# A change to a kernel

A Trainium2 kernel in Tile for eight cores. Each change is traced through the code before it is run; then its result is given, and at the end why.

## The inputs

From the reference program:

~~~python
kernel_name = 'mk_conv_preact_d2_conv_nhwc256_f8c1e7'
~~~

The reference program's inputs, by name, type and shape, before any split over the cores:

~~~text
x: bfloat16 [1, 128, 256, 256]
L0_conv_ln_w: bfloat16 [128, 256, 256]
L0_conv_ln_b: bfloat16 [128, 256, 256]
L0_conv_wq: bfloat16 [256, 128]
L0_conv_wk: bfloat16 [256, 128]
L0_conv_wv: bfloat16 [256, 128]
L0_conv_wb: bfloat16 [4, 128]
L0_conv_wg_w: bfloat16 [256, 128]
L0_conv_wg_b: bfloat16 [256]
L0_conv_wrep_w: bfloat16 [128, 256]
L0_conv_wrep_b: bfloat16 [128]
L1_conv_nonbatched_bias: bfloat16 [1, 8, 256, 256]
L1_conv_Wq: bfloat16 [256, 256]
L1_conv_Wk: bfloat16 [256, 256]
L1_conv_Wv: bfloat16 [256, 256]
L1_conv_Wg: bfloat16 [256, 256]
L1_conv_gating_bias: bfloat16 [256]
L1_conv_Wo: bfloat16 [256, 256]
L1_conv_bo: bfloat16 [256]
~~~

## The kernel

This version passes the check below. Parts that the changes do not touch are left out, as marked.

~~~python
import concourse.bass as bass
import concourse.tile as tile
from concourse import mybir
from concourse.libnrt import ArmIdentity
from concourse.masks import make_identity
from concourse.kernels.custom_comms.mesh import (
    tile_mesh_allgather_device,
    tile_mesh_alltoall_device,
)
from concourse.kernels.custom_comms.operand import get_peer_info
dt = mybir.dt
ACT = mybir.ActivationFunctionType
ALU = mybir.AluOpType
AX = mybir.AxisListType
NB_MAX = 48.0
BIAS_MAX = 30.0
REC_MAX = 1e18
REC_MIN = 1e-33
BF, FH, F32, FR = dt.bfloat16, dt.float16, dt.float32, dt.float32r
GROUPS = [list(range(8))]
CORE3 = ("core_a", "core_b", "hbm")
ROWS = 32
CH = 16
def input_shard_spec():
    return {
        "x": (None, None, CORE3, None),
        "L0_conv_ln_w": (None, CORE3, None),
        "L0_conv_ln_b": (None, CORE3, None),
    }
def kernel(tc, ins, outs):
    nc = tc.nc
    out = outs[0]
    PE, DVE, SC, POOL = nc.tensor, nc.vector, nc.scalar, nc.gpsimd
    stage = nc.dram_tensor("gather_stage", [8, CH, 256, 256], BF)
    with tc.sbuf_pool(name="const", bufs=1) as cp:
        id_b = cp.tile([128, 128], BF, name="id_b")
        id_h = cp.tile([128, 128], FH, name="id_h")
        ones_b = cp.tile([128, 128], BF, name="ones_b")
        ones_n = cp.tile([128, 128], BF, name="ones_n")
        POOL.memset(ones_n[:], 2.0**-18)
        DVE.memset(ones_b[:], 1.0)
        make_identity(nc, id_b[:])
        make_identity(nc, id_h[:])
        shift = cp.tile([128, 1], F32, name="shift")
        DVE.memset(shift[:], -20.0)
        shift1 = cp.tile([128, 1], F32, name="shift1")
        DVE.memset(shift1[:], 20.0)
        w1 = {n: cp.tile([128, 2, 256], BF, name="w1_" + n) for n in ("q", "k", "v", "g", "o")}
        nbT = cp.tile([128, 8, 2, 256], BF, name="nbT")
        gb1 = cp.tile([128, 2], F32, name="gb1")
        bo1 = cp.tile([128, 2], F32, name="bo1")
        bn2 = cp.tile([128, 2, 8, 6], F32, name="bn2")
        recs = cp.tile([128, 2 * ROWS, 4], F32, name="recs")
        lw = cp.tile([128, ROWS, 256], BF, name="lw", tag="A")
        raw1 = cp.tile([128, 13, 2, 256], BF, name="raw1")
        gbr = cp.tile([128, 4], BF, name="gbr")
        blk = cp.tile([128, 128], F32, name="blk")
# ... lines 58 to 63 left out
        Mp = [cp.tile([128, 2, 4, 32], BF, name=f"Mp{a}") for a in range(4)]
        for m in Mp:
            POOL.memset(m[:], 0.0)
        dummy = cp.tile([128, 2], F32, name="dummy")
        rmax = cp.tile([128, 2], F32, name="rmax")
        nbmax = cp.tile([128, 9], F32, name="nbmax")
        doubts = cp.tile([128, 4], F32, name="doubts")
        flag = cp.tile([128, 1], mybir.dt.int32, name="flag")
        ones_f = cp.tile([128, 128], F32, name="ones_f")
# ... lines 73 to 77 left out
        ):
            def bank(shape, dtype=F32, name="m"):
                return ps.tile(shape, dtype, name=name, tag="m", bufs=4)
            def pair_bank(shape, name="S"):
                return ps.tile(shape, F32, name=name, tag="S", bufs=2)
            x = lp.tile([128, ROWS, 256], BF, name="x")
            lb = lp.tile([128, ROWS, 256], BF, name="lb", tag="B")
            with tc.manual_schedule(engines={mybir.EngineType.SP}):
# ... lines 86 to 90 left out
                wqT = lp.tile([128, 256], FH, name="wqT")
                wkT = lp.tile([128, 256], FH, name="wkT")
                wgT = lp.tile([128, 256], FH, name="wgT")
                wvT = lp.tile([128, 256], FH, name="wvT")
                wbT = lp.tile([128, 4], FH, name="wbT")
                wrT = lp.tile([128, 2, 128], BF, name="wrT")
# ... lines 97 to 100 left out
                raw["wr"] = lp.tile([128, 256], BF, name="raw_wr")
                gb0 = lp.tile([128, 2], BF, name="gb0")
                gb0h = lp.tile([128, 2], F32, name="gb0h")
                rb0 = lp.tile([128, 128], BF, name="rb0")
                acc = [bank([128, 512], name=f"acc{a}") for a in range(2)]
                for t in range(16):
                    sq = wp.tile([128, 512], BF, name="sq", bufs=3)
                    xc = x[:, 2 * t : 2 * t + 2].rearrange("p r j -> p (r j)")
                    if t % 2:
                        SC.activation(sq[:], xc, ACT.Square)
                    else:
                        DVE.tensor_tensor(sq[:], xc, xc, ALU.mult)
                    PE.matmul(acc[0][:], ones_n[:], xc, start=t == 0, stop=t == 15)
                    PE.matmul(acc[1][:], ones_n[:], sq[:], start=t == 0, stop=t == 15)
                st = lp.tile([128, 64], F32, name="st")
# ... lines 116 to 122 left out
                stall = lp.tile([128, 8, 64], F32, name="stall", tag="ga")
                tile_mesh_allgather_device(tc, stall[:], st[:], "R p f -> S p R f", replica_groups=GROUPS)
                DVE.tensor_copy(lb[:, 16:24, :8], stall[:, :, :8])
                raw["wb"] = lp.tile([4, 128], BF, name="raw_wb")
# ... lines 127 to 129 left out
                for n in ("wv", "wg_w", "wq", "wk"):
                    raw[n] = lp.tile([128, 2, 128], BF, name="raw_" + n)
# ... lines 132 to 143 left out
            tot = lp.tile([128, 64], F32, name="tot")
            DVE.tensor_reduce(tot[:], stall[:].rearrange("p r f -> p f r"), AX.X, ALU.add)
            mean, ex2 = tot[:, :32], tot[:, 32:]
            var = lp.tile([128, 32], F32, name="var")
            u = lp.tile([128, 32], F32, name="u")
            ratio = lp.tile([128, 32], F32, name="ratio")
            lnv = lp.tile([128, 1], F32, name="lnv")
            ma = lp.tile([128, 32], F32, name="ma")
# ... lines 152 to 159 left out
            sd, u = u, lp.tile([128, 32], F32, name="u2")
            DVE.reciprocal(u[:], sd[:])
            DVE.scalar_tensor_tensor(ma[:], mean, -1.0, u[:], ALU.mult, ALU.mult)
            xl = lp.tile([128, ROWS * 256], FH, name="xl")
            xl3 = xl[:].rearrange("p (r j) -> p r j", j=256)
            tn = lp.tile([128, ROWS, 256], F32, name="tn", tag="V0")
            bloc = lp.tile([128, 2, 4, ROWS], FH, name="bloc")
            pbias = [bank([128, ROWS, 4], name="pbias") for _ in range(2)]
            wrp = lp.tile([128, 4, 64], BF, name="wrp")
            def centre(g):
                js = slice(8 * g, 8 * g + 8)
                if g < 16:
                    SC.activation(
                        tn[:, :, js], x[:, :, js], ACT.Identity, bias=ma[:, g : g + 1], scale=u[:, g : g + 1]
                    )
                else:
                    DVE.tensor_scalar(
                        tn[:, :, js], x[:, :, js], mean[:, g : g + 1], u[:, g : g + 1], ALU.subtract, ALU.mult
                    )
            def affine(j0, j1, op):
                js = slice(j0, j1)
                if j0 >= 160:
                    if op == 0:
                        POOL.tensor_tensor(tn[:, :, js], tn[:, :, js], lw[:, :, js], ALU.mult)
                    else:
                        for rs in (slice(16, 32), slice(0, 16)):
                            POOL.tensor_tensor(xl3[:, rs, js], tn[:, rs, js], lb[:, rs, js], ALU.add)
                elif op == 0:
                    DVE.tensor_tensor(xl3[:, :, js], tn[:, :, js], lw[:, :, js], ALU.mult)
                else:
                    for rs in (slice(16, 32), slice(0, 16)):
                        DVE.tensor_tensor(xl3[:, rs, js], xl3[:, rs, js], lb[:, rs, js], ALU.add)
            def warm_up(j0):
                for t in range(4):
                    wb = bank([128, 512], name="warm1")
                    PE.matmul(wb[:], id_h[:], xl3[:, 8 * t : 8 * t + 8, j0 : j0 + 64], start=True, stop=True)
            def weights():
                for n, dst, sc in (("wq", wqT, 0.125), ("wk", wkT, 1.0), ("wv", wvT, 1.0), ("wg_w", wgT, 1.0)):
                    pt = bank([128, 256], BF)
                    for t in range(2):
                        PE.transpose(pt[:, t * 128 : t * 128 + 128], raw[n][:, t], id_b[:])
                    SC.activation(dst[:], pt[:], ACT.Copy, scale=sc)
            def weights_out():
                DVE.tensor_scalar(gb0h[:], gb0[:], 0.5, None, ALU.mult)
                DVE.tensor_copy(wrp[:], raw["wr"][:].rearrange("o (c h) -> o h c", h=4))
                pt = bank([128, 2, 128], BF)
                for t in range(2):
                    PE.transpose(pt[:, t], wrp[:, 2 * t : 2 * t + 2].rearrange("o h c -> o (h c)"), id_b[:])
                DVE.tensor_copy(wrT[:], pt[:])
            def pair_bias(jt):
                for r in range(ROWS):
                    k0 = 256 * r + 128 * jt
                    PE.matmul(pbias[jt][:, r], xl[:, k0 : k0 + 128], wbT[:], start=True, stop=True)
                DVE.tensor_copy(bloc[:, jt], pbias[jt][:].rearrange("p r h -> p h r"))
            def values(r, how):
                n = 2 if how == "two" else 1
                if n == 2:
                    pv = pair_bank([128, 2, 2, 256], name="pv")[:]
                else:
                    pv = bank([128, 1, 2, 256], name="pv1")[:]
                for q in range(n):
                    for jt in range(2):
                        k0 = 256 * (r + q) + 128 * jt
                        PE.matmul(pv[:, q, jt], xl[:, k0 : k0 + 128], wvT[:], start=True, stop=True)
                dst = vx[:, r : r + n, :, :, :64].rearrange("p q t h c -> p (q t) h c")
                src = pv.rearrange("p q t (h c) -> p (q t) h c", h=4)
                if how == "dve":
                    DVE.tensor_copy(dst, src)
                else:
                    SC.copy(dst, src)
            EVERY = {
                mybir.EngineType.PE, mybir.EngineType.Activation, mybir.EngineType.DVE, mybir.EngineType.Pool,
            }
            with tc.manual_schedule(engines=EVERY):
                for g in range(26):
                    centre(g + 20 if g < 6 else g - 6)
                for g in range(26, 32):
                    centre(g)
# ... lines 238 to 247 left out
                affine(128, 160, 1)
                SC.activation(dummy[:], u[:, :2], ACT.Exp, scale=0.0)
                pt = bank([128, 4], BF)
                PE.transpose(pt[:], raw["wb"][:], id_b[:4, :4])
                SC.copy(wbT[:], pt[:])
                weights()
                warm_up(0)
                pair_bias(0)
                pair_bias(1)
                vx = lp.tile([128, ROWS, 2, 4, 65], FH, name="vx", tag="V0")
                POOL.memset(vx[:, :, :, :, 64:65], 2.0)
                ball = lp.tile([128, 8, 256], FH, name="ball", tag="ga")
# ... lines 260 to 262 left out
            def prepare(k):
                if k < 5:
                    pt = bank([128, 2, 2, 128], BF)
                    for jt in range(2):
                        for t in range(2):
                            PE.transpose(pt[:, jt, t], raw1[:, 8 + k, t, 128 * jt : 128 * jt + 128], id_b[:])
                    SC.copy(w1["qkvgo"[k]][:], pt[:].rearrange("p j t e -> p j (t e)"))
                elif k < 13:
                    h = k - 5
# ... lines 272 to 277 left out
                    if h % 4:
                        SC.activation(nbT[:, h], pt[:], ACT.Exp)
                    else:
                        SC.copy(nbT[:, h], pt[:])
            top = lp.tile([128, 2], F32, name="top")
            DVE.tensor_reduce(
                top[:, 1:2], bloc[:].rearrange("p t h r -> p (t h r)"), AX.X, ALU.max, apply_absolute_value=True
            )
            DVE.tensor_scalar(doubts[:, 1:2], top[:, 1:2], BIAS_MAX, None, ALU.is_gt)
            DVE.tensor_scalar(gb1[:], gbr[:, :2], 0.5, None, ALU.mult)
            DVE.tensor_copy(bo1[:], gbr[:, 2:])
            biasT = lp.tile([128, 2, 256], FH, name="biasT")
            biasE = lp.tile([128, 4, 2, 256], BF, name="biasE")
            def expand(h):
                src = ball[:].rearrange("p R (t h r) -> p h t R r", t=2, h=4)[:, h]
                if h == 0:
                    DVE.tensor_copy(biasT[:].rearrange("p t (R r) -> p t R r", R=8), src)
                else:
                    SC.activation(biasE[:, h].rearrange("p t (R r) -> p t R r", R=8), src, ACT.Exp)
            x1 = cp.tile([128, 2, 8, 2, CH, 16], FH, name="x1", tag="A")
            N0 = 2 * ROWS
            qs, ks, gts, Ps, os_, ogs = {}, {}, {}, {}, {}, {}
            qk = lp.tile([128, 2, 2, 2, 512], FR, name="qk", tag="B")
            Xs = []
            def swap(h):
                if h == 0:
                    Xs.append(cp.tile([128, 2, 8, 2, CH, 16], FH, name="X", tag="X"))
                X = Xs[0]
                tile_mesh_alltoall_device(
                    tc,
                    X[:, h].rearrange("p s j c i -> p s (j c i)"),
                    x1[:, h].rearrange("p s j c i -> p s (j c i)"),
                    replica_groups=GROUPS,
                )
            def gate(rr, g):
                if g == 0:
                    gts[rr] = wp.tile([128, 2, 512], FH, name="gT", bufs=6)
                pg = bank([128, 512], name="pg")
                PE.matmul(
                    pg[:], wgT[:, 128 * g : 128 * g + 128], xl[:, 512 * rr : 512 * rr + 512], start=True, stop=True
                )
                SC.activation(gts[rr][:, g], pg[:], ACT.Tanh, bias=gb0h[:, g : g + 1], scale=0.5)
            def project(rr, part):
                if part == 0:
# ... lines 322 to 329 left out
                if part % 2:
                    SC.copy(dst[:, g], pq[:])
                else:
                    DVE.tensor_copy(dst[:, g], pq[:])
            def scores(u):
                r, g = u // 2, u % 2
                qT, kT, c0 = qs[r // 2], ks[r // 2], 256 * (r % 2)
                S = pair_bank([128, 2, 2, 256])
                if g == 0:
                    PE.matmul(S[:, 0], id_h[:], biasT[:], start=True, stop=False)
                for kt in range(2):
                    for b in range(2):
                        pp = slice(64 * b, 64 * b + 64)
                        PE.matmul(
                            S[:, b, kt],
                            kT[pp, g, c0 + 128 * kt : c0 + 128 * kt + 128],
                            qT[pp, g, c0 : c0 + 256],
                            start=b + g > 0,
                            stop=b + g > 0 or kt == 1,
                        )
                Ps[u] = wp.tile([128, 2, 2, 256], BF, name="P", bufs=4)
                SC.activation(Ps[u][:], S[:], ACT.Exp, bias=shift[:])
            def scale(u):
                POOL.tensor_tensor(Ps[u][:, 1], Ps[u][:, 1], biasE[:, 2 * (u % 2) + 1], ALU.mult)
                if u % 2 == 1:
                    DVE.tensor_tensor(Ps[u][:, 0], Ps[u][:, 0], biasE[:, 2], ALU.mult)
            def average(u):
                r, g = u // 2, u % 2
                P = Ps.pop(u)
                if g == 0:
                    os_[r] = wp.tile([128, 2, 4, 64], FH, name="o")
                O = bank([128, 2, 2, 65], name="O")
                for qt in range(2):
                    for b in range(2):
                        for kt in range(2):
                            PE.matmul(
                                O[:, qt, b],
                                P[:, b, kt, 128 * qt : 128 * qt + 128],
                                vx[:, r, kt, 2 * g + b],
                                start=kt == 0,
                                stop=kt == 1,
                            )
                rec = recs[:, u].rearrange("p (t b) -> p t b", t=2)
                DVE.reciprocal(rec, O[:, :, :, 64])
                return O
            def divide(u, O):
                r, g = u // 2, u % 2
                rec = recs[:, u].rearrange("p (t b) -> p t b", t=2)
                DVE.tensor_tensor(
                    os_[r][:, :, 2 * g : 2 * g + 2],
                    O[:, :, :, :64],
                    rec.unsqueeze(3).to_broadcast([128, 2, 2, 64]),
                    ALU.mult,
                )
            def turn(r):
                o = os_.pop(r)
                oT = bank([128, 2, 256], FH, name="oT")
                for g in range(2):
                    for qt in range(2):
                        PE.transpose(
                            oT[:, g, 128 * qt : 128 * qt + 128],
                            o[:, qt, 2 * g : 2 * g + 2].rearrange("p h c -> p (h c)"),
                            id_h[:],
                        )
                ogs[r] = wp.tile([128, 2, 256], FH, name="og")
# ... lines 395 to 397 left out
            def finish_row(r):
                og = ogs.pop(r)
                y = bank([128, 2, 128], name="y")
                for jt in range(2):
                    js = slice(128 * jt, 128 * jt + 128)
                    PE.matmul(y[:, jt], og[:, 0, js], wrT[:, 0], start=True, stop=False)
                    PE.matmul(y[:, jt], og[:, 1, js], wrT[:, 1], start=False, stop=False)
                    PE.matmul(y[:, jt], x[:, r, js], id_b[:], start=False, stop=True)
                DVE.tensor_tensor(
                    x1[:, r // 16, :, :, :, r % 16].rearrange("p s t c -> p t s c"),
# ... lines 408 to 414 left out
            ALL = {
                mybir.EngineType.PE, mybir.EngineType.Activation, mybir.EngineType.DVE, mybir.EngineType.Pool,
            }
            with tc.manual_schedule(engines=ALL):
# ... lines 419 to 428 left out
                    gate(0, g)
                values(8, "two")
                for r in (10, 11):
                    values(r, "dve")
                for g in range(2):
                    gate(1, g)
                expand(0)
                scores(0)
                expand(1)
                scale(0)
                expand(3)
                expand(2)
                for u in range(N0 + 4):
                    if u + 1 < N0:
                        scores(u + 1)
                    if 0 <= u - 1 < N0:
                        O = average(u - 1)
                    if u // 4 + 1 < ROWS // 2:
# ... lines 447 to 477 left out
        ):
            def bank(shape, dtype=F32, name="m"):
                return ps.tile(shape, dtype, name=name, tag="m", bufs=4)
            mvx = lp.tile([128, 5], F32, name="mvx")
            mv = mvx[:, :4].rearrange("p (a b) -> p a b", a=2)
            DVE.tensor_reduce(mvx[:, 4:5], doubts[:, 1:4], AX.X, ALU.add)
            tmp = lp.tile([128, 2], F32, name="tmp")
# ... lines 485 to 488 left out
            mva = lp.tile([128, 8, 5], F32, name="mva")
# ... lines 490 to 493 left out
            X = Xs[0]
            ms = lp.tile([128, 5], F32, name="ms")
# ... lines 496 to 498 left out
            gs = lp.tile([128, 2, 2], F32, name="gs")
            DVE.tensor_copy(gs[:], pst[:])
            rj = lp.tile([128, 2], F32, name="rj")
# ... lines 502 to 507 left out
            SC.activation(rj[:], rj[:], ACT.Sqrt)
            SC.activation(dummy[:], rj[:], ACT.Exp, scale=0.0)
            sd, rj = rj, lp.tile([128, 2], F32, name="rj2")
            DVE.reciprocal(rj[:], sd[:])
            V = lp.tile([128, CH, 2, 8, 33], FH, name="V")
            POOL.memset(V[:, :, :, :, 32:33], 2.0)
            xn = lp.tile([128, 2, CH, 256], FH, name="xn")
            def normalise(c0, c1):
                for jt in range(2):
                    for h in range(2):
                        DVE.tensor_scalar(
                            xn[:, jt, c0:c1].rearrange("p c (s h i) -> p h s c i", s=8, h=2)[:, h],
                            X[:, h, :, jt, c0:c1],
                            gs[:, jt, 0:1],
                            rj[:, jt : jt + 1],
                            ALU.subtract,
                            ALU.mult,
                        )
            widen = lp.tile([128, 2, 128], FH, name="widen")
            offset = lp.tile([128, 2, 128], F32, name="offset")
            row = lp.tile([128, 256], F32, name="row")
            def residual():
                for jt in range(2):
                    POOL.tensor_scalar(widen[:, jt], id_h[:], sd[:, jt : jt + 1], None, ALU.mult)
                    POOL.tensor_scalar(
                        offset[:, jt], ones_f[:], gs[:, jt, 0:1], bo1[:, jt : jt + 1], ALU.mult, ALU.add
                    )
                    POOL.tensor_tensor(ident[:, jt], ones_f[:], id_h[:], ALU.mult)
            def residual_row():
                pr = bank([128, 256], name="pr")
                for jt in range(2):
                    PE.matmul(
                        pr[:, 128 * jt : 128 * jt + 128], offset[:, jt], ident[:, jt], start=True, stop=True
                    )
                SC.copy(row[:], pr[:])
            ident = lp.tile([128, 2, 128], F32, name="ident")
            with tc.collective(replica_groups=GROUPS, shared_outs=[stage[:]], sems=8, alternate_barrier_sems=True) as cc:
# ... lines 545 to 563 left out
                def arms():
                    for arm in tc.SwitchCoreId([mybir.EngineType.Pool], n=128):
                        rank = arm.logical % 8
                        yield arm, rank, arm.logical - rank
                def send(c, ot):
                    for arm, rank, base in arms():
                        if c == 0:
                            cc.wait_entry_barrier(synchronizes=[stage[:]])
                        if rank:
# ... lines 573 to 580 left out
                            )
                        else:
                            nc.gpsimd.dma_start(out[0, c].rearrange("(t p) j -> p t j", p=128), ot[:])
                def collect(b):
# ... lines 585 to 597 left out
                N1 = 4 * CH
                qs, ks, gs_, Mss, Ps, Os, os_, ogs, recs1 = {}, {}, {}, {}, {}, {}, {}, {}, {}
                def where(n):
                    return n // 4, (n // 2) % 2, n % 2
                def project(c2, part):
                    if part == 0:
                        qs[c2] = wp.tile([128, 2, 2, 256], FR, name="qT1", bufs=3)
                        ks[c2] = wp.tile([128, 2, 2, 256], FR, name="kT1", bufs=3)
                        gs_[c2] = wp.tile([128, 2, 2, 256], FH, name="gT1", bufs=3)
                    if part < 6:
# ... lines 608 to 619 left out
                        if n == "q":
                            SC.activation(d, pq[:], ACT.Copy, scale=32.0**-0.5)
                        elif n == "k":
                            SC.copy(d, pq[:])
                        else:
                            SC.activation(d, pq[:], ACT.Tanh, bias=gb1[:, e : e + 1], scale=0.5)
                    else:
                        c = 2 * c2 + part - 6
                        pv = bank([128, 2, 256], name="pv")
                        for it in range(2):
                            for jt in range(2):
# ... lines 631 to 636 left out
                                )
                        SC.copy(V[:, c, :, :, :32], pv[:].rearrange("p t (h d) -> p t h d", h=8))
                def scores(n1, n2):
                    two = n2 is not None and 0 <= n2 < N1
                    one = n1 is not None and n1 < N1
                    S1, S2 = [None] * 2, [None] * 2
                    if two:
                        c, g, hp = where(n2)
                        for b in range(2):
                            S2[b] = ps.tile([128, 2, 256], F32, name="S2", tag="S2", bufs=2)
                            if b + hp == 0:
                                PE.matmul(S2[b][:], id_b[:], nbT[:, 4 * g + 2 * hp + b], start=True, stop=False)
                        Ms = Mss[n2 // 2]
                        for b in range(2):
                            pp = slice(32 * (2 * hp + b), 32 * (2 * hp + b) + 32)
                            PE.matmul(
                                S2[b][:],
                                ones_b[pp, :],
                                Ms[pp].unsqueeze(1).to_broadcast([32, 2, 256]),
                                start=b + hp > 0,
                                stop=False,
                                tile_position=(32 * (2 * hp + b), 0),
                            )
                    if one:
                        for b in range(2):
                            S1[b] = ps.tile([128, 2, 256], F32, name="S1", tag="S1", bufs=2)
                    for t in range(2):
# ... lines 664 to 675 left out
                        if two:
                            c, g, hp = where(n2)
                            for b in range(2):
                                pp = slice(32 * (2 * hp + b), 32 * (2 * hp + b) + 32)
                                PE.matmul(
                                    S2[b][:, t],
                                    ks[c // 2][pp, g, c % 2, 128 * t : 128 * t + 128],
                                    qs[c // 2][pp, g, c % 2],
                                    start=False,
                                    stop=t == 1,
                                    tile_position=(32 * (2 * hp + b), 0),
                                )
                    if two:
                        P = Ps[n2] = wp.tile([128, 2, 2, 256], BF, name="P1", bufs=5)
                        SC.activation(P[:, 1], S2[1][:], ACT.Exp, bias=shift1[:])
                        POOL.tensor_tensor(P[:, 1], P[:, 1], nbT[:, 4 * g + 2 * hp + 1], ALU.mult)
                        if hp:
                            SC.activation(P[:, 0], S2[0][:], ACT.Exp, bias=shift1[:])
                        else:
                            SC.activation(P[:, 0], S2[0][:], ACT.Exp)
                    if one:
                        c, g, hp = where(n1)
                        m = Mp[(n1 // 2) % 4]
                        for b in range(2):
                            DVE.tensor_reduce(m[:, :, 2 * hp + b, 0], S1[b][:], AX.X, ALU.max, negate=True)
                def scale(n):
                    c, g, hp = where(n)
                    if hp:
                        POOL.tensor_tensor(Ps[n][:, 0], Ps[n][:, 0], nbT[:, 4 * g + 2], ALU.mult)
                def turn_max(G):
                    MT = bank([128, 256], BF, name="MT")
                    m = Mp[G % 4]
                    for qt in range(2):
                        PE.transpose(
                            MT[:, 128 * qt : 128 * qt + 128], m[:, qt].rearrange("p h e -> p (h e)"), id_b[:]
                        )
                    Mss[G] = wp.tile([128, 256], BF, name="Ms")
                    SC.copy(Mss[G][:], MT[:])
                def average(n):
                    c, g, hp = where(n)
                    P = Ps.pop(n)
                    if g == 0 and hp == 0:
                        os_[c] = wp.tile([128, 2, 256], FH, name="o1")
                    if hp == 0:
                        Os[n // 2] = bank([128, 2, 4, 33], name="O")
                    O = Os[n // 2]
                    for qt in range(2):
                        for b in range(2):
                            for kt in range(2):
                                PE.matmul(
                                    O[:, qt, 2 * hp + b],
                                    P[:, b, kt, 128 * qt : 128 * qt + 128],
                                    V[:, c, kt, 4 * g + 2 * hp + b],
                                    start=kt == 0,
                                    stop=kt == 1,
                                )
                    if hp == 1:
                        rec = wp.tile([128, 2, 4], F32, name="rec1")
                        DVE.reciprocal(rec[:], O[:, :, :, 32])
                        recs1[n // 2] = rec
                def divide(n):
                    c, g, hp = where(n)
                    if hp == 1:
                        O, rec = Os.pop(n // 2), recs1.pop(n // 2)
                        DVE.tensor_tensor(
                            os_[c][:, :, 128 * g : 128 * g + 128].rearrange("p t (h d) -> p t h d", h=4),
                            O[:, :, :, :32],
                            rec[:].unsqueeze(3).to_broadcast([128, 2, 4, 32]),
                            ALU.mult,
                        )
                def turn(c):
                    o = os_.pop(c)
                    oT = bank([128, 2, 256], FH, name="oT")
                    for g in range(2):
                        for qt in range(2):
                            PE.transpose(
                                oT[:, g, 128 * qt : 128 * qt + 128], o[:, qt, 128 * g : 128 * g + 128], id_h[:]
                            )
                    ogs[c] = wp.tile([128, 2, 256], FH, name="og1")
                    DVE.scalar_tensor_tensor(ogs[c][:], gs_[c // 2][:, :, c % 2], 1.0, oT[:], ALU.add, ALU.mult)
                def finish_channel(c):
                    og = ogs.pop(c)
                    ot = wp.tile([128, 2, 256], BF, name="ot", bufs=3)
                    y = bank([128, 2, 256], name="y")
                    for it in range(2):
                        isl = slice(128 * it, 128 * it + 128)
                        PE.matmul(y[:, it], og[:, 0, isl], w1["o"][:, 0], start=True, stop=False)
                        PE.matmul(y[:, it], og[:, 1, isl], w1["o"][:, 1], start=False, stop=False)
                        for jt in range(2):
                            PE.matmul(
                                y[:, it, 128 * jt : 128 * jt + 128],
                                xn[:, jt, c, isl],
                                widen[:, jt],
                                start=False,
                                stop=jt == 1,
                            )
# ... lines 772 to 814 left out
def exact(tc, ins, out):
    nc = tc.nc
    PE, DVE, SC, POOL = nc.tensor, nc.vector, nc.scalar, nc.gpsimd
    stage = nc.dram_tensor("gather_exact", [8, 8, 128, 1024], BF)
    with tc.sbuf_pool(name="x_const", bufs=1) as cp:
        id_b = cp.tile([128, 128], BF, name="id_b")
        id_h = cp.tile([128, 128], FH, name="id_h")
        ones_b = cp.tile([128, 128], BF, name="ones_b")
        make_identity(nc, id_b[:])
        make_identity(nc, id_h[:])
        DVE.memset(ones_b[:], 1.0)
        w1 = {n: cp.tile([128, 2, 256], BF, name="w1_" + n) for n in ("q", "k", "v", "g", "o")}
        Mp = [cp.tile([128, 2, 4, 32], BF, name=f"Mp{a}") for a in range(4)]
        for m in Mp:
            POOL.memset(m[:], 0.0)
        gb1 = cp.tile([128, 2], F32, name="gb1")
        bo1 = cp.tile([128, 256], BF, name="bo1")
        x1 = cp.tile([128, 8, 2, CH, ROWS], FH, name="x1")
        bn2 = cp.tile([128, 2, 8, 6], F32, name="bn2")
# ... lines 834 to 837 left out
        ):
            def bank(shape, dtype=F32, name="m"):
                return ps.tile(shape, dtype, name=name, tag="m", bufs=4)
            def pair_bank(shape, name="S"):
                return ps.tile(shape, F32, name=name, tag="S", bufs=2)
            x = lp.tile([128, ROWS, 256], BF, name="x")
            for t in range(4):
                nc.sync.dma_start(x[:, 8 * t : 8 * t + 8], ins["x"][0, :, 8 * t : 8 * t + 8])
            wqT = lp.tile([128, 256], FR, name="wqT")
            wkT = lp.tile([128, 256], FR, name="wkT")
            wgT = lp.tile([128, 256], FR, name="wgT")
            wvT = lp.tile([128, 256], FR, name="wvT")
            wbT = lp.tile([128, 4], FR, name="wbT")
            wrT = lp.tile([128, 2, 128], BF, name="wrT")
            raw = {}
            for n in ("wq", "wk", "wv", "wg_w"):
                raw[n] = lp.tile([128, 2, 128], BF, name="raw_" + n)
                nc.scalar.dma_start(raw[n][:], ins["L0_conv_" + n][:].rearrange("(t p) c -> p t c", p=128))
            raw["wb"] = lp.tile([4, 128], BF, name="raw_wb")
            nc.scalar.dma_start(raw["wb"][:], ins["L0_conv_wb"][:, :])
            raw["wr"] = lp.tile([128, 256], BF, name="raw_wr")
            nc.scalar.dma_start(raw["wr"][:], ins["L0_conv_wrep_w"][:, :])
            gb0 = lp.tile([128, 2], BF, name="gb0")
            nc.scalar.dma_start(gb0[:], ins["L0_conv_wg_b"][:].rearrange("(t p) -> p t", p=128))
            gb0h = lp.tile([128, 2], F32, name="gb0h")
            DVE.tensor_scalar(gb0h[:], gb0[:], 0.5, None, ALU.mult)
            rb0 = lp.tile([128, 128], BF, name="rb0")
# ... lines 865 to 874 left out
            wrp = lp.tile([128, 4, 64], BF, name="wrp")
# ... lines 876 to 880 left out
            for t in range(16):
                sq = wp.tile([128, 512], BF, name="sq")
# ... lines 883 to 886 left out
            st = lp.tile([128, 64], F32, name="st")
# ... lines 888 to 894 left out
            stall = lp.tile([128, 8, 64], F32, name="stall", tag="ga")
            tile_mesh_allgather_device(tc, stall[:], st[:], "R p f -> S p R f", replica_groups=GROUPS)
            tot = lp.tile([128, 64], F32, name="tot")
# ... lines 898 to 900 left out
            var = lp.tile([128, 32], F32, name="var")
            u = lp.tile([128, 32], F32, name="u")
            ratio = lp.tile([128, 32], F32, name="ratio")
            lnv = lp.tile([128, 1], F32, name="lnv")
# ... lines 905 to 913 left out
            mj = lp.tile([128, 256], F32, name="mj")
            aj = lp.tile([128, 256], F32, name="aj")
            for dst, src in ((mj, mean), (aj, u[:])):
                DVE.tensor_copy(
                    dst[:].rearrange("p (g e) -> p g e", e=8), src.unsqueeze(2).to_broadcast([128, 32, 8])
                )
            xl = lp.tile([128, ROWS * 256], FR, name="xl")
            vx = lp.tile([128, 64, 4, 65], FH, name="vx")
            gT = lp.tile([128, 2, ROWS * 256], FH, name="gT")
            POOL.memset(vx[:, :, :, 64:65], 1.0)
            pb = pair_bank([128, 64, 4], name="pb")
            for t in range(8):
                r = slice(4 * t, 4 * t + 4)
                lw = wp.tile([128, 4, 256], BF, name="lw")
                lb = wp.tile([128, 4, 256], BF, name="lb")
                nc.sync.dma_start(lw[:], ins["L0_conv_ln_w"][:, r])
                nc.sync.dma_start(lb[:], ins["L0_conv_ln_b"][:, r])
                t1 = wp.tile([128, 4, 256], F32, name="t1")
# ... lines 932 to 942 left out
                for s in range(4):
# ... lines 944 to 947 left out
                    k = 8 * t + 2 * s
                    SC.copy(vx[:, k : k + 2, :, :64], pv[:].rearrange("p q (h c) -> p q h c", h=4))
                for s in range(2):
                    cs = slice(1024 * t + 512 * s, 1024 * t + 512 * s + 512)
                    for g in range(2):
                        pg = bank([128, 512])
                        PE.matmul(pg[:], wgT[:, 128 * g : 128 * g + 128], xl[:, cs], start=True, stop=True)
                        SC.activation(gT[:, g, cs], pg[:], ACT.Tanh, bias=gb0h[:, g : g + 1], scale=0.5)
            bloc = lp.tile([128, 2, 4, ROWS], FH, name="bloc")
            DVE.tensor_copy(
                bloc[:].rearrange("p t h r -> p r t h"), pb[:].rearrange("p (r t) h -> p r t h", t=2)
            )
            ball = lp.tile([128, 8, 256], FH, name="ball", tag="ga")
# ... lines 961 to 963 left out
            biasT = lp.tile([128, 4, 2, 256], FH, name="biasT")
            for h in range(4):
                DVE.tensor_copy(
                    biasT[:, h].rearrange("p t (R r) -> p t R r", R=8),
                    ball[:].rearrange("p R (t h r) -> p h t R r", t=2, h=4)[:, h],
                )
            biasN = lp.tile([128, 4, 2, 256], FH, name="biasN")
            for h in range(4):
                pt = bank([128, 2, 256], FH, name="bt")
                for qt in range(2):
                    for kt in range(2):
                        PE.transpose(
                            pt[:, qt, 128 * kt : 128 * kt + 128], biasT[:, h, kt, 128 * qt : 128 * qt + 128], id_h[:]
                        )
                DVE.tensor_copy(biasN[:, h], pt[:])
            for rr in range(ROWS // 2):
                qT = wp.tile([128, 2, 512], FR, name="qT")
                kT = wp.tile([128, 2, 512], FR, name="kT")
# ... lines 982 to 987 left out
                for r2 in range(2):
                    r = 2 * rr + r2
                    o = wp.tile([128, 2, 4, 64], FH, name="o")
                    m = Mp[r % 4]
                    for h in range(4):
                        pp = slice(64 * (h % 2), 64 * (h % 2) + 64)
                        S = bank([128, 2, 256], name="S1")
                        PE.matmul(S[:], id_h[:], biasN[:, h], start=True, stop=False)
                        for qt in range(2):
                            PE.matmul(
                                S[:, qt],
                                qT[pp, h // 2, 256 * r2 + 128 * qt : 256 * r2 + 128 * qt + 128],
                                kT[pp, h // 2, 256 * r2 : 256 * r2 + 256],
                                start=False,
                                stop=qt == 1,
                            )
                        DVE.tensor_reduce(m[:, :, h, 0], S[:], AX.X, ALU.max, negate=True)
                    MT = bank([128, 256], BF, name="MT")
                    for qt in range(2):
                        PE.transpose(
                            MT[:, 128 * qt : 128 * qt + 128], m[:, qt].rearrange("p h e -> p (h e)"), id_b[:]
                        )
                    Ms = wp.tile([128, 256], BF, name="Ms0")
                    SC.copy(Ms[:], MT[:])
                    for g in range(2):
                        S = pair_bank([128, 2, 2, 256])
                        for b in range(2):
                            PE.matmul(
                                S[:, b], id_h[:], biasT[:, 2 * g + b], start=True, stop=False
                            )
                        for b in range(2):
                            pp = slice(32 * (2 * g + b), 32 * (2 * g + b) + 32)
                            PE.matmul(
                                S[:, b],
                                ones_b[pp, :],
                                Ms[pp].unsqueeze(1).to_broadcast([32, 2, 256]),
                                start=False,
                                stop=False,
                                tile_position=(32 * (2 * g + b), 0),
                            )
                        for kt in range(2):
                            for b in range(2):
                                pp = slice(64 * b, 64 * b + 64)
                                PE.matmul(
                                    S[:, b, kt],
                                    kT[pp, g, 256 * r2 + 128 * kt : 256 * r2 + 128 * kt + 128],
                                    qT[pp, g, 256 * r2 : 256 * r2 + 256],
                                    start=False,
                                    stop=kt == 1,
                                )
                        P = wp.tile([128, 2, 2, 256], BF, name="P", bufs=3)
                        SC.activation(P[:], S[:], ACT.Exp)
                        O = bank([128, 2, 2, 65])
                        for qt in range(2):
# ... lines 1042 to 1050 left out
                        den = wp.tile([128, 2, 2], F32, name="den")
                        rec = wp.tile([128, 2, 2], F32, name="rec")
# ... lines 1053 to 1061 left out
                    for g in range(2):
                        for qt in range(2):
                            PE.transpose(
                                oT[:, g, 128 * qt : 128 * qt + 128],
                                o[:, qt, 2 * g : 2 * g + 2].rearrange("p h c -> p (h c)"),
                                id_h[:],
                            )
                    og = wp.tile([128, 2, 256], FH, name="og")
# ... lines 1070 to 1073 left out
                    for jt in range(2):
                        js = slice(128 * jt, 128 * jt + 128)
                        PE.matmul(y[:, jt], og[:, 0, js], wrT[:, 0], start=True, stop=False)
                        PE.matmul(y[:, jt], og[:, 1, js], wrT[:, 1], start=False, stop=False)
                        PE.matmul(y[:, jt], x[:, r, js], id_b[:], start=False, stop=True)
                    for jt in range(2):
                        DVE.tensor_tensor(x1[:, :, jt, :, r], y[:, jt].rearrange("p (s c) -> p s c", s=8),
# ... lines 1081 to 1091 left out
        ):
            def bank(shape, dtype=F32, name="m"):
                return ps.tile(shape, dtype, name=name, tag="m", bufs=4)
            def pair_bank(shape, name="S"):
                return ps.tile(shape, F32, name=name, tag="S", bufs=2)
            nbT = lp.tile([128, 8, 2, 256], BF, name="nbT")
            nbN = lp.tile([128, 8, 2, 256], BF, name="nbN")
            for n, key in (("q", "Wq"), ("k", "Wk"), ("v", "Wv"), ("g", "Wg"), ("o", "Wo")):
                rw = wp.tile([128, 2, 256], BF, name="rw")
# ... lines 1101 to 1116 left out
            gbr = lp.tile([128, 2], BF, name="gbr")
# ... lines 1118 to 1120 left out
            blk = lp.tile([128, 128], F32, name="blk")
# ... lines 1122 to 1127 left out
            mv = lp.tile([128, 2, 2], F32, name="mv")
            tmp = lp.tile([128, 2], F32, name="tmp")
# ... lines 1130 to 1133 left out
            mva = lp.tile([128, 8, 4], F32, name="mva")
# ... lines 1135 to 1137 left out
            X = lp.tile([128, 8, 2, CH, ROWS], FH, name="X")
# ... lines 1139 to 1144 left out
            ms = lp.tile([128, 4], F32, name="ms")
# ... lines 1146 to 1148 left out
            gs = lp.tile([128, 2, 2], F32, name="gs")
            DVE.tensor_copy(gs[:], pst[:])
            rj = lp.tile([128, 2], F32, name="rj")
# ... lines 1152 to 1156 left out
            xn = lp.tile([128, 2, CH, 256], FH, name="xn")
# ... lines 1158 to 1167 left out
            Xr = lp.tile([128, 2, CH, 256], FH, name="Xr")
# ... lines 1169 to 1171 left out
            V = lp.tile([128, CH, 2, 8, 33], FH, name="V")
            POOL.memset(V[:, :, :, :, 32:33], 1.0)
            with tc.collective(replica_groups=GROUPS, shared_outs=[stage[:]], sems=8, alternate_barrier_sems=True) as cc:
                pas = {a.logical: a.pa for a in (ArmIdentity(k, n=128) for k in range(128))}
                def exchange(q, ot):
                    for arm in tc.SwitchCoreId([mybir.EngineType.Pool, mybir.EngineType.SP], n=128):
                        rank = arm.logical % 8
                        base = arm.logical - rank
                        if rank:
                            if q < 8:
# ... lines 1182 to 1189 left out
                                )
                        else:
                            if q == 0:
                                cc.wait_entry_barrier(synchronizes=[stage[:]])
# ... lines 1194 to 1209 left out
                for c2 in range(CH // 2):
                    qT = wp.tile([128, 2, 2, 256], FH, name="qT1")
                    kT = wp.tile([128, 2, 2, 256], FH, name="kT1")
                    gT1 = wp.tile([128, 2, 2, 256], FH, name="gT1")
                    for n, dst in (("q", qT), ("k", kT), ("g", gT1)):
                        for e in range(2):
# ... lines 1216 to 1227 left out
                            elif n == "k":
                                SC.copy(d, pq[:])
                            else:
                                SC.activation(d, pq[:], ACT.Tanh, bias=gb1[:, e : e + 1], scale=0.5)
                    ot = wp.tile([128, 2, 2, 256], BF, name="ot")
                    for cc2 in range(2):
                        c = 2 * c2 + cc2
                        pv = bank([128, 2, 256])
                        for it in range(2):
                            for jt in range(2):
# ... lines 1238 to 1243 left out
                                )
                        SC.copy(V[:, c, :, :, :32], pv[:].rearrange("p t (h d) -> p t h d", h=8))
                        o = wp.tile([128, 2, 256], FH, name="o1")
                        for g in range(2):
                            m = Mp[(2 * c + g) % 4]
                            for hp in range(2):
                                S = pair_bank([128, 2, 2, 256])
                                for b in range(2):
                                    PE.matmul(S[:, b], id_b[:], nbN[:, 4 * g + 2 * hp + b], start=True, stop=False)
                                for qt in range(2):
                                    for b in range(2):
                                        pp = slice(32 * (2 * hp + b), 32 * (2 * hp + b) + 32)
                                        PE.matmul(
                                            S[:, b, qt],
                                            qT[pp, g, cc2, 128 * qt : 128 * qt + 128],
                                            kT[pp, g, cc2],
                                            start=False,
                                            stop=qt == 1,
                                            tile_position=(32 * (2 * hp + b), 0),
# ... lines 1263 to 1270 left out
                            MT = bank([128, 256], BF, name="MT")
                            for qt in range(2):
                                PE.transpose(
                                    MT[:, 128 * qt : 128 * qt + 128],
                                    m[:, qt].rearrange("p h e -> p (h e)"),
                                    id_b[:],
                                )
                            Ms = wp.tile([128, 256], BF, name="Ms")
                            SC.copy(Ms[:], MT[:])
                            O = bank([128, 2, 4, 33], name="O")
                            for hp in range(2):
                                S = pair_bank([128, 2, 2, 256])
                                for b in range(2):
                                    PE.matmul(S[:, b], id_b[:], nbT[:, 4 * g + 2 * hp + b], start=True, stop=False)
                                for b in range(2):
                                    pp = slice(32 * (2 * hp + b), 32 * (2 * hp + b) + 32)
# ... lines 1287 to 1303 left out
                                P = wp.tile([128, 2, 2, 256], BF, name="P1", bufs=3)
# ... lines 1305 to 1315 left out
                            den = wp.tile([128, 2, 4], F32, name="den1")
                            rec = wp.tile([128, 2, 4], F32, name="rec1")
# ... lines 1318 to 1331 left out
                        og = wp.tile([128, 2, 256], FH, name="og1")
# ... lines 1333 to 1352 left out
~~~

## The check

Each version is built for the chip and then run in the instruction-level simulator with its race detector on. The run must end, and the outputs must be finite and agree with the reference within bounds. A version can fail by a data race, a semaphore race, a deadlock, NaN or inf, wrong values, a read of memory that it has not written, or a refusal by the build. The simulator fills memory that was never written with NaN and refuses most reads of bytes that still belong to an earlier tile. Tile gives a tile its slot at its first write; tiles of one tag take their slots in the order in which the code first writes them, while other ready work may be reordered; a deadlock over slots is found when the kernel is built.

## Change 1, to the kernel above

~~~diff
--- before.py
+++ after.py
@@ -43,8 +43,6 @@
         make_identity(nc, id_h[:])
         shift = cp.tile([128, 1], F32, name="shift")
         DVE.memset(shift[:], -20.0)
-        shift1 = cp.tile([128, 1], F32, name="shift1")
-        DVE.memset(shift1[:], 20.0)
         w1 = {n: cp.tile([128, 2, 256], BF, name="w1_" + n) for n in ("q", "k", "v", "g", "o")}
         nbT = cp.tile([128, 8, 2, 256], BF, name="nbT")
         gb1 = cp.tile([128, 2], F32, name="gb1")
@@ -286,14 +284,12 @@
             DVE.tensor_scalar(doubts[:, 1:2], top[:, 1:2], BIAS_MAX, None, ALU.is_gt)
             DVE.tensor_scalar(gb1[:], gbr[:, :2], 0.5, None, ALU.mult)
             DVE.tensor_copy(bo1[:], gbr[:, 2:])
-            biasT = lp.tile([128, 2, 256], FH, name="biasT")
             biasE = lp.tile([128, 4, 2, 256], BF, name="biasE")
             def expand(h):
                 src = ball[:].rearrange("p R (t h r) -> p h t R r", t=2, h=4)[:, h]
-                if h == 0:
-                    DVE.tensor_copy(biasT[:].rearrange("p t (R r) -> p t R r", R=8), src)
-                else:
-                    SC.activation(biasE[:, h].rearrange("p t (R r) -> p t R r", R=8), src, ACT.Exp)
+                SC.activation(
+                    biasE[:, h].rearrange("p t (R r) -> p t R r", R=8), src, ACT.Exp, bias=shift[:]
+                )
             x1 = cp.tile([128, 2, 8, 2, CH, 16], FH, name="x1", tag="A")
             N0 = 2 * ROWS
             qs, ks, gts, Ps, os_, ogs = {}, {}, {}, {}, {}, {}
@@ -335,8 +331,6 @@
                 r, g = u // 2, u % 2
                 qT, kT, c0 = qs[r // 2], ks[r // 2], 256 * (r % 2)
                 S = pair_bank([128, 2, 2, 256])
-                if g == 0:
-                    PE.matmul(S[:, 0], id_h[:], biasT[:], start=True, stop=False)
                 for kt in range(2):
                     for b in range(2):
                         pp = slice(64 * b, 64 * b + 64)
@@ -344,15 +338,14 @@
                             S[:, b, kt],
                             kT[pp, g, c0 + 128 * kt : c0 + 128 * kt + 128],
                             qT[pp, g, c0 : c0 + 256],
-                            start=b + g > 0,
-                            stop=b + g > 0 or kt == 1,
+                            start=True,
+                            stop=True,
                         )
                 Ps[u] = wp.tile([128, 2, 2, 256], BF, name="P", bufs=4)
-                SC.activation(Ps[u][:], S[:], ACT.Exp, bias=shift[:])
+                SC.activation(Ps[u][:], S[:], ACT.Exp)
             def scale(u):
                 POOL.tensor_tensor(Ps[u][:, 1], Ps[u][:, 1], biasE[:, 2 * (u % 2) + 1], ALU.mult)
-                if u % 2 == 1:
-                    DVE.tensor_tensor(Ps[u][:, 0], Ps[u][:, 0], biasE[:, 2], ALU.mult)
+                DVE.tensor_tensor(Ps[u][:, 0], Ps[u][:, 0], biasE[:, 2 * (u % 2)], ALU.mult)
             def average(u):
                 r, g = u // 2, u % 2
                 P = Ps.pop(u)
@@ -432,12 +425,12 @@
                     values(r, "dve")
                 for g in range(2):
                     gate(1, g)
-                expand(0)
                 scores(0)
-                expand(1)
+                for h in (1, 0):
+                    expand(h)
                 scale(0)
-                expand(3)
-                expand(2)
+                for h in (3, 2):
+                    expand(h)
                 for u in range(N0 + 4):
                     if u + 1 < N0:
                         scores(u + 1)
@@ -687,12 +680,9 @@
                                 )
                     if two:
                         P = Ps[n2] = wp.tile([128, 2, 2, 256], BF, name="P1", bufs=5)
-                        SC.activation(P[:, 1], S2[1][:], ACT.Exp, bias=shift1[:])
+                        SC.activation(P[:, 1], S2[1][:], ACT.Exp)
                         POOL.tensor_tensor(P[:, 1], P[:, 1], nbT[:, 4 * g + 2 * hp + 1], ALU.mult)
-                        if hp:
-                            SC.activation(P[:, 0], S2[0][:], ACT.Exp, bias=shift1[:])
-                        else:
-                            SC.activation(P[:, 0], S2[0][:], ACT.Exp)
+                        SC.activation(P[:, 0], S2[0][:], ACT.Exp)
                     if one:
                         c, g, hp = where(n1)
                         m = Mp[(n1 // 2) % 4]
@@ -710,7 +700,7 @@
                             MT[:, 128 * qt : 128 * qt + 128], m[:, qt].rearrange("p h e -> p (h e)"), id_b[:]
                         )
                     Mss[G] = wp.tile([128, 256], BF, name="Ms")
-                    SC.copy(Mss[G][:], MT[:])
+                    SC.activation(Mss[G][:], MT[:], ACT.Copy, bias=20.0 / 32)
                 def average(n):
                     c, g, hp = where(n)
                     P = Ps.pop(n)
~~~

### Trace

1. The hunks, in diff order.
 - Const: `shift1` [128,1] F32 and its memset go.
 - `expand`: `biasT` [128,2,256] FH goes. Every head h now writes `biasE[:, h]` by ScalarE Exp with `bias=shift[:]`.
 - First-stage `scores`: the seed matmul of `biasT` into `S[:, 0]` goes, each matmul becomes `start=True, stop=True`, and Exp loses `bias=shift[:]`.
 - `scale(u)`: a VectorE multiply of `Ps[u][:, 0]` by `biasE[:, 2 * (u % 2)]` for every u, not only odd u.
 - Prologue: order becomes scores(0), expand(1), expand(0), scale(0), expand(3), expand(2).
 - Second-stage `scores`: the three Exp calls have no shift.
 - `turn_max`: `SC.copy` becomes ACT.Copy with `bias=20.0 / 32` into `Mss[G]` (BF, from PSUM `MT`).

2. Removed names. `shift1` was read only in the two second-stage Exp calls that the diff rewrites. `biasT` of `kernel` was read only in the seed matmul, and `exact` has its own tile of that name. `shift` is still memset to -20.0 by VectorE in pool `cp`, ahead of the first `expand`. Space shrinks by 1024 + 4 bytes per partition before padding. No printed line still needs either name.

3. PSUM flags in first-stage `scores`. `S` is [128,2,2,256] F32, 4096 bytes, two banks; `S[:, b]` is one bank. Order for u=0 (g=0): kt=0,b=0 into bank 0 columns 0-255; kt=0,b=1 into bank 1; kt=1,b=0 into bank 0 columns 256-511; kt=1,b=1 into bank 1. Does the second `start=True` in bank 0 damage the kt=0 result? The Trainium skill's PSUM page says that `first_mm` clears only bits, not data, and nothing accumulates onto those columns later. Every column 0-511 of each bank is written once, so the data stand.

4. Row tiles. b=0 uses partitions 0-63, b=1 uses 64-127, so two row tiles can run together. The PSUM page warns that different row tiles may not write one bank at once. Here b=0 always goes to bank 0 and b=1 to bank 1, and each bank sees one row tile. The removed 128-row seed was the only other writer of the tile `S`. No collision arises.

5. First-stage arithmetic. Before, head 0: exp(s + bias - 20); head 1: exp(s - 20)·exp(bias). After: exp(s)·exp(bias - 20) for all four heads. For u=0, g=0: b=1 uses `biasE[:, 1]`, b=0 uses `biasE[:, 0]`. For u=1: b=1 uses `biasE[:, 3]`, b=0 uses `biasE[:, 2]`. For u=63 the same as u=1. Head number is 2g+b in `vx[:, r, kt, 2 * g + b]`, so the indices match. The total factor is unchanged, so `recs` keep their scale against `REC_MAX` and `REC_MIN`.

6. Range of the unshifted Exp. Could exp(s) overflow? F32 and BF reach about 3.4e38, s near 88; the former form overflowed near 108. The query weights carry a 0.125 factor and the inputs are layer-normalised, and the drawn inputs passed with a guard on `recs`. The printed lines do not give the weight scale, so some risk is left. On the low side exp(bias - 20) at bias = -30 is e^-50, about 2e-22, normal in BF. Head 0 gains two BF roundings, as the other three heads already have.

7. Writer before reader for `biasE`. expand(1) and expand(0) are traced before scale(0), which reads heads 1 and 0. expand(3) and expand(2) precede the loop, and the first odd scale needs u=1; part of the loop is left out, but no loop line can precede the prologue. `ball` is read by expand as before. Each ScalarE Exp takes FH from SBUF, writes BF to SBUF, and uses a [128,1] F32 bias: legal, with a pointer bias supported by the engine.

8. Slots and queues under the fixed schedule. Does the new even-u VectorE multiply create a cycle? It waits for Exp of `Ps[u]` on ScalarE, which waits for PE scores, which wait for `S` slot release by an earlier ScalarE read. For u=0: scores(0) and Exp come earlier in trace order. `scale(u)` already issued a GpSimd write for each u before `average(u)` could read P, so the VectorE multiply stands ahead of that `DVE.reciprocal(rec, O...)`. Every new wait points backward in the traced order, and `P` keeps 4 buffers with the same first writer. The waits removed with `biasT` only loosen PE. The lines placing `scale` inside the loop are left out, but they are unchanged and served the same P.

9. Concurrent in-place writes. GpSimd works on `Ps[u][:, 1]`, VectorE on `Ps[u][:, 0]`: disjoint free ranges of one tile, both SBUF, starting at partition 0. They already coexisted for odd u. Matmuls in `average` read both, and Tile tracks both writers. The port lock costs time only.

10. Second stage, the +20. `Mp` is zero except element e=0 of each 32-wide group, holding -max. Transposed, each head owns 32 partitions of `MT`: one with -max, 31 with 0. After Copy with bias: bf16(-max + 0.625) and 31 times 0.625, exact in BF. `ones_b[pp, :]` sums 32 rows: 31·0.625 = 19.375, plus 0.625 - max, giving 20 - max. Is all of `Mss[G]` written? `MT` is [128,256], both qt halves are transposed, and the Copy covers all of it.

11. Does BF rounding of -max + 0.625 matter? The term varies only by query column in `S2[b]` [128 keys, 2, 256 queries] and is added to every key, both t halves through the broadcast. Numerator and the 2.0 column of `V` carry the same factor, so it cancels in `divide`.

12. Head with b + hp == 0. Formerly its Exp had no shift; now it receives +20 through `Ms` as well. It cancels likewise. Size: at nb = 48, e^68 is about 3.4e29; 512 times that is 1.7e32, and its reciprocal about 6e-33 remains normal F32. The other heads already had e^20·e^nb. For hp=1, b=0 the later `scale` by nbT is unchanged.

13. Legality of `SC.activation(..., ACT.Copy, bias=20.0 / 32)`. The skill gives func(scale·in + bias) with immediate scale and bias; the id list notes separate Copy operand handling, without detail. PSUM BF read at an aligned address and SBUF BF write are legal. A builder refusal is not supported by any printed line.

14. Weighing. No new wait points forward, no bank of a first-stage `S` tile meets two row tiles, no byte is read before its writer. The riskiest new access is scale(0) reading `biasE[:, 0]`, closed by `for h in (1, 0): expand(h)` ahead of it. Residual risks are exp(s) range and the Copy bias operand. The forecast is a pass.

Verdict before the run: it passes the check (chance of passing: 90 in 100).

### Result

The version passed the check.

## Why change 1 passed

A near version produced NaN or inf:

~~~text
concourse.bass_interp.WorkerFailure: Worker process crashed during simulation: 1 (exit code 1), 2 (exit code 1), 3 (exit code 1), 4 (exit code 1), 5 (exit code 1), 6 (exit code 1), 7 (exit code 1), 8 (exit code 1)
Worker 1 raised bass_rust.NonfiniteError: dt.float32@S2_3010_set:[[512, 128], [1, 512]]_acted has 65535 nonfinite elements, 99.99847412109375%
(The other workers' errors are in this exception's `raised`, and on stderr.)
~~~

From that version to this one:

~~~diff
--- before.py
+++ after.py
@@ -701,5 +701,5 @@
                         )
                     Mss[G] = wp.tile([128, 256], BF, name="Ms")
-                    SC.activation(Mss[G][:], MT[:], ACT.Copy, bias=20.0)
+                    SC.activation(Mss[G][:], MT[:], ACT.Copy, bias=20.0 / 32)
                 def average(n):
                     c, g, hp = where(n)
~~~

The place most easily broken is the constant that carries the second stage's +20. It left the Exp bias (`shift1`) and entered `Mss[G]`, which a matmul then sums: `ones_b[pp, :]` adds all 32 rows of a head's slice of `Ms`. Only one of those rows holds -max; the other 31 come from the zeros of `Mp`. The Copy's bias falls on every row alike, so the shift that reaches `S2` is 32 times the bias.

`SC.activation(Mss[G][:], MT[:], ACT.Copy, bias=20.0 / 32)` gives 32 × 0.625 = 20, so `S2` holds score + 20 - max (plus the `nbT` seed where `b + hp == 0`), and 0.625 is exact in bf16. The same factor enters the numerator and the `V` column of 2.0, so `divide` cancels it.

The near version wrote `bias=20.0`: 32 × 20 = 640. Exp of about 640 exceeds fp32, whose limit is near e^88. The message fits: the `_acted` result on `S2_3010`, a [128, 512] tile, has 65535 nonfinite elements of 65536. Which of the Exp calls on `S2` it was, the message does not say.

The deciding rule, that the matmul sums over its 32 partitions, comes from the code together with the skill's definition of a matmul as `lhsT.T @ rhs`.

On a chip. No chip run of this version is shown, and a pass in the simulator leaves that open.

The trace in hindsight. Step 10 decided it: it counted 31 × 0.625 = 19.375 and added 0.625 - max to reach 20 - max, the very sum that the near version gets wrong. Step 1 miscounts one hunk: the three Exp calls of the second-stage `scores` became two, since the `if hp` branches merged; nothing rests on that count. Step 12's e^68, about 3.4e29, and 512 times that, about 1.7e32, hold when recounted. The pass settles the doubts of step 6 (Exp without shift in the first stage) for the inputs run, and of step 13 (Copy with an immediate bias) for the build and the simulator. Step 8 rested in part on left-out loop lines, and said so; step 6 left the weight scale open.

To carry over. When a shift moves from an activation's bias into an operand that a ones matmul sums, divide it by the number of rows summed, zero-filled rows included, and check that Exp's input stays below about 88.
